# A change to a kernel

A Trainium2 kernel in raw Bass. Each change is traced through the code before it is run; then its result is given, and at the end why.

## The inputs

From the reference program:

~~~python
kernel_name = 'mk_adj_preln_d2_adj_r2_05ae72'
_drawn_inputs = setup_inputs
def setup_inputs(seed: int=0):
    np.random.seed(seed)
    _w = jnp.asarray
    def _rec_inputs():
        import jax
        import jax.numpy as jnp
        _gk = jax.random.key(seed)
        x = -0.0005207 + 1.001 * jax.random.normal(jax.random.fold_in(_gk, 1), (4096, 128), jnp.float32)
        _a = jax.random.bernoulli(jax.random.fold_in(_gk, 2), 0.00195312, (4096, 4096))
        _a = jnp.logical_or(_a, jnp.swapaxes(_a, -1, -2))
        _a = jnp.logical_or(_a, jnp.eye(4096, dtype=bool))
        _af = _a.astype(jnp.float32)
        _af = _af * jax.random.uniform(jax.random.fold_in(_gk, 3), (4096, 4096), jnp.float32, 0.05, 1)
        adj = _af
        return (x, adj)
    x, adj = _rec_inputs()
    def _L0_gnn_setup():
        import jax, jax.numpy as jnp
        import numpy as np
        N = 4096
        F_IN = 128
        F_OUT = 128
        key = jax.random.key(seed)
        k1, k2, k3, k4 = jax.random.split(key, 4)
        return {'input': jax.random.normal(k1, (N, F_IN), dtype=jnp.float32), 'adj': jax.random.uniform(k2, (N, N), dtype=jnp.float32), 'weight': jax.random.normal(k3, (F_IN, F_OUT), dtype=jnp.float32) * (1.0 / np.sqrt(F_OUT)), 'bias': jax.random.normal(k4, (F_OUT,), dtype=jnp.float32) * (1.0 / np.sqrt(F_OUT))}
    _L0_gnn_all = _L0_gnn_setup()
    _L0_gnn_in = {k: v for k, v in _L0_gnn_all.items() if k in ('weight', 'bias')}
    del _L0_gnn_all
    def _L1_gnn_setup():
        import jax, jax.numpy as jnp
        import numpy as np
        N = 4096
        D = 128
        CUTOFF = 1.0
        MU = 1.0
        SIGMA = 0.5
        def sensitivity(r, mu, sigma):
            return jnp.exp(-(1.0 / r - 1.0 / mu) ** 2 / (2.0 * sigma * sigma))
        key = jax.random.key(seed)
        k_z, k_d, k_w = jax.random.split(key, 3)
        z = jax.random.normal(k_z, (N, D), dtype=jnp.float32)
        dist_matrix = jax.random.uniform(k_d, (N, N), dtype=jnp.float32) * 2.0 + 0.05
        W = jax.random.normal(k_w, (D, D), dtype=jnp.float32)
        B = jnp.zeros((D,), dtype=jnp.float32)
        return {'z': z, 'dist_matrix': dist_matrix, 'W': W, 'B': B}
    _L1_gnn_all = _L1_gnn_setup()
    _L1_gnn_in = {k: v for k, v in _L1_gnn_all.items() if k in ('W', 'B')}
    del _L1_gnn_all
    return {'x': x, 'adj': adj, 'L0_gnn_weight': _L0_gnn_in['weight'], 'L0_gnn_bias': _L0_gnn_in['bias'], 'L1_gnn_W': _L1_gnn_in['W'], 'L1_gnn_B': _L1_gnn_in['B']}
def setup_inputs(seed=0):
    import zlib
    import numpy as np
    out = dict(_drawn_inputs(seed))
    spreads = {'L1_gnn_B': (0.0, 0.388)}
    factors = {}
    for name, (base, spread) in spreads.items():
        noise = np.random.default_rng([zlib.crc32(name.encode()), seed]).standard_normal(out[name].shape)
        drawn = base * np.exp(spread * noise) if base else spread * noise
        out[name] = jnp.asarray(drawn.astype(out[name].dtype))
    for name, factor in factors.items():
        out[name] = (out[name] * factor).astype(out[name].dtype)
    return out
~~~

## The kernel

This version passes the check below.

~~~python
import concourse.bass as bass
from concourse import mybir
from contextlib import ExitStack
P = 128
Q = 4
R = P // Q
N = 4096
D = 128
QCOLS = N // Q
KB = N // P
SUB = 4
SLAB = SUB * P
SLABS = N // SLAB
CHUNKS = 4
CCOLS = QCOLS // CHUNKS
KC = KB // CHUNKS
GROUPS = SLAB // R
ROW = GROUPS * CCOLS
PIECE = ROW // 2
PASSES = 3
MADE_IN = (((3, 1), (1, 1)), ((0, 1), (1, 0), (2, 1)), ((0, 0), (2, 0), (3, 0)))
BUFFERS = 3
KEPT = MADE_IN[0] + MADE_IN[1]
EPS = 1e-5
TINY = 2.0 ** -60
def graph_layers(nc, x, adj, w0, b0, w1, b1, out):
    f32 = mybir.dt.float32
    ALU, ACT, AX = mybir.AluOpType, mybir.ActivationFunctionType, mybir.AxisListType
    made = nc.dram_tensor("edge_weights", [SLABS, 1 + len(KEPT), P, PIECE], f32, kind="Internal").ap()
    made_at = {half: 1 + i for i, half in enumerate(KEPT)}
    cols_v = adj.rearrange("(s g r) (q c n) -> q g c r s n", g=SLABS, r=R, q=Q, c=CHUNKS)
    x_v = x.rearrange("(q t r) f -> q r t f", q=Q, r=R)
    out_v = out.rearrange("(q t g r) f -> q g r t f", q=Q, g=SLABS, t=SUB)
    ctx = ExitStack()
    with ctx:
        def sb(name, shape, dt=f32):
            return ctx.enter_context(nc.sbuf_tensor(name, shape, dt))
        def pb(name, shape):
            return ctx.enter_context(nc.psum_tensor(name, shape, f32))
        def sem(name):
            return ctx.enter_context(nc.semaphore(name))
        chunk = [sb(f"chunk{c}", [P, ROW]) for c in range(CHUNKS)]
        chunk_t = [sb(f"chunk_t{n}", [P, KC, SLAB]) for n in range(2)]
        odds = [sb(f"odds{n}", [P, PIECE]) for n in range(BUFFERS)]
        recip = [sb(f"recip{n}", [P, PIECE]) for n in range(BUFFERS)]
        tokens = sb("tokens", [P, KB, D])
        support = sb("support", [P, KB, D])
        message = sb("message", [P, KB, D])
        weight = [sb("weight0", [P, D]), sb("weight1", [P, D])]
        bias = [sb("bias0", [P, D]), sb("bias1", [P, D])]
        ident = sb("ident", [P, P])
        tiny = sb("tiny", [P, 1])
        fold = message[:, 0:Q, :]
        row_part = message[:, Q:2 * Q, :].rearrange("p c (g s) -> p c g s", g=SLABS)
        row_sum = message[:, 2 * Q, :]
        degree = sb("degree", [P, KB])
        dinv = sb("dinv", [P, KB])
        dtmp = sb("dtmp", [P, KB])
        dlog = sb("dlog", [P, KB])
        mean = sb("mean", [P, SUB])
        var = sb("var", [P, SUB])
        vlog = sb("vlog", [P, SUB])
        rstd = sb("rstd", [P, SUB])
        rtmp = sb("rtmp", [P, SUB])
        centred = sb("centred", [P, SUB, D])
        hidden = sb("hidden", [P, SUB, D])
        hidden_t = sb("hidden_t", [P, SLAB])
        acc_t = sb("acc_t", [P, SLAB])
        result = sb("result", [P, SUB, D])
        acc = pb("acc", [P, SLAB])
        hbank = pb("hbank", [P, SLAB])
        xbank = pb("xbank", [P, SUB, D])
        inputs_in = sem("inputs_in")
        loaded = [[sem(f"loaded{c}_{h}") for h in range(2)] for c in range(CHUNKS)]
        constants = sem("constants")
        summed = sem("summed")
        parts_added = sem("parts_added")
        folded = sem("folded")
        dve_step = sem("dve_step")
        var_ready = sem("var_ready")
        rstd_seed = sem("rstd_seed")
        small_log = sem("small_log")
        hidden_ready = sem("hidden_ready")
        hidden_turned = sem("hidden_turned")
        hidden_t_ready = sem("hidden_t_ready")
        projected = sem("projected")
        support_raw = sem("support_raw")
        degree_ready = sem("degree_ready")
        dinv_seed = sem("dinv_seed")
        support_ready = sem("support_ready")
        bias_added = sem("bias_added")
        turned = sem("turned")
        multiplied = sem("multiplied")
        acc_out = sem("acc_out")
        acc_turned = sem("acc_turned")
        x1_kept = sem("x1_kept")
        message_ready = sem("message_ready")
        masked = sem("masked")
        complemented = sem("complemented")
        squared = sem("squared")
        ln_done = sem("ln_done")
        inverted = sem("inverted")
        divided = [sem(f"divided{r}") for r in range(BUFFERS)]
        weighed = sem("weighed")
        spilled = [sem(f"spilled{r}") for r in range(BUFFERS)]
        result_ready = sem("result_ready")
        stored = sem("stored")
        block = ctx.enter_context(nc.Block())
        def pieces(t):
            return len(MADE_IN[t])
        def number(piece):
            t, g, r = piece
            return SLABS * sum(pieces(u) for u in range(t)) + pieces(t) * g + r
        def before(t, g, j, lag):
            g, r = g + (t == PASSES - 1) + (j - lag) // pieces(t), (j - lag) % pieces(t)
            if not isinstance(g, int) or 0 <= g < SLABS:
                return t, g, r
            if g >= SLABS or t == 1:
                return None
            return 1, SLABS + g, r
        def started(t, g, j):
            return before(t, g, j, 0)
        def uses(piece):
            t, g, r = piece
            return g + 1 + SLABS * sum(r < pieces(u) for u in range(t))
        def previous(piece):
            t, g, r = piece
            if not isinstance(g, int) or g > 0:
                return t, g - 1, r
            if t == 0 or r >= pieces(t - 1) and t == 1:
                return None
            return t - 1, SLABS - 1, r
        POOL_DIVIDES = ((1, 0), (1, 1), (1, 2), (0, 1), (2, 1))
        def wait_divided(eng, piece):
            eng.wait_ge(divided[piece[2]], uses(piece))
        def wait_spilled(eng, piece):
            eng.wait_ge(spilled[piece[2]], 16 * uses(piece))
        def divide(eng, piece):
            r = piece[2]
            eng.wait_ge(inverted, number(piece) + 1)
            eng.wait_ge(complemented, number(piece) + 1)
            eng.tensor_tensor(odds[r][:, :], odds[r][:, :], recip[r][:, :], ALU.mult).then_inc(divided[r], 1)
        def source(piece):
            c, h = MADE_IN[piece[0]][piece[2]]
            return chunk[c][:, h * PIECE:(h + 1) * PIECE]
        def wait(eng, s, value):
            if not isinstance(value, int) or value > 0:
                eng.wait_ge(s, value)
        def of_slab(t, g):
            tiles = t.rearrange("p (t g) ... -> p g t ...", g=SLABS)
            return tiles[:, g] if isinstance(g, int) else tiles[:, bass.ds(g, 1)].squeeze(1)
        def per_row(t):
            return t.unsqueeze(2).to_broadcast([P, SUB, D])
        def at(view, g, *rest):
            if isinstance(g, int):
                return view[(g,) + rest]
            return view[(bass.ds(g, 1),) + rest].squeeze(0)
        LOAD, KEPT_LOAD = Q * 16, 16
        def quarter(t, q):
            return t[q * R:(q + 1) * R]
        def load(t, g, c, h):
            half = chunk[c][:, h * PIECE:(h + 1) * PIECE]
            if t == PASSES - 1 and (c, h) in KEPT:
                i = KEPT.index((c, h))
                wait_spilled(nc.sync, (0, g, i) if i < pieces(0) else (1, g, i - pieces(0)))
                nc.sync.dma_start(half, at(made, g, made_at[c, h])).then_inc(loaded[c][h], 16)
                return
            for q in (2, 0, 3, 1):
                dst = quarter(half, q).rearrange("r (s n) -> r s n", n=CCOLS)
                nc.sync.dma_start(dst, at(cols_v[q], g, c, slice(None), slice(h * GROUPS // 2, (h + 1) * GROUPS // 2)))\
                  .then_inc(loaded[c][h], 16)
        def wait_loaded(eng, t, g, c, h):
            each = KEPT_LOAD if t == PASSES - 1 and (c, h) in KEPT else LOAD
            eng.wait_ge(loaded[c][h], LOAD * SLABS * t + each * (g + 1))
        SUM_ORDER = (0, 3, 1, 2)
        def slot_summed(eng, g, c):
            eng.wait_ge(summed, CHUNKS * g + SUM_ORDER.index(c) + 1)
        def slot_turned(eng, t, g, c):
            eng.wait_ge(turned, CHUNKS * ((t - 1) * SLABS + g) + c + 1)
        def slot_masked(eng, piece):
            eng.wait_ge(masked, number(piece) + 1)
        @block.sync
        def _(sp):
            def load_inputs():
                for q in range(Q):
                    sp.dma_start(quarter(tokens, q), x_v[q]).then_inc(inputs_in, 16)
                sp.dma_start(weight[0][:, :], w0).then_inc(inputs_in, 16)
                sp.dma_start(weight[1][:, :], w1).then_inc(inputs_in, 16)
                for n, b in enumerate((b0, b1)):
                    sp.dma_start(bias[n][:, :], b.rearrange("(o f) -> o f", o=1).to_broadcast([P, D]))\
                      .then_inc(inputs_in, 16)
            for n, c in enumerate(SUM_ORDER):
                load(0, 0, c, 0)
                load(0, 0, c, 1)
                if n == 0:
                    load_inputs()
            def after_sums(g, t, to):
                slot_summed(sp, g, 0)
                load(t, to, 0, 0)
                load(t, to, 0, 1)
                slot_masked(sp, (0, g, 0))
                load(t, to, 3, 0)
                load(t, to, 3, 1)
                slot_masked(sp, (0, g, 1))
                load(t, to, 1, 0)
                load(t, to, 1, 1)
                slot_summed(sp, g, 2)
                load(t, to, 2, 0)
                load(t, to, 2, 1)
            def after_first(g, t, to):
                for c in range(CHUNKS):
                    slot_turned(sp, 1, g, c)
                    if c == 3:
                        load(t, to, c, 0)
                        load(t, to, c, 1)
                    else:
                        made_h = MADE_IN[1][c][1]
                        load(t, to, c, 1 - made_h)
                        slot_masked(sp, (1, g, c))
                        load(t, to, c, made_h)
            def store(g):
                sp.wait_ge(result_ready, g + 1)
                for q in range(Q):
                    sp.dma_start(at(out_v[q], g), quarter(result, q)).then_inc(stored, 16)
            def after_second(g):
                inside = not isinstance(g, int)
                for r, c in enumerate((0, 2, 3)):
                    if inside or 0 <= g < SLABS - 1:
                        slot_turned(sp, 2, g, c)
                        load(2, g + 1, c, 1)
                    if inside or g < SLABS - 2:
                        slot_masked(sp, (2, g + 1, r))
                        load(2, g + 2, c, 0)
                    if r == 0 and (inside or 0 <= g < SLABS - 1):
                        slot_turned(sp, 2, g, 1)
                        load(2, g + 1, 1, 0)
                        load(2, g + 1, 1, 1)
            with sp.Fori(0, SLABS - 1) as g:
                after_sums(g, 0, g + 1)
            after_sums(SLABS - 1, 1, 0)
            with sp.Fori(0, SLABS - 1) as g:
                after_first(g, 1, g + 1)
            after_first(SLABS - 1, 2, 0)
            after_second(-1)
            after_second(0)
            with sp.Fori(1, SLABS - 2) as g:
                after_second(g)
                store(g - 1)
            after_second(SLABS - 2)
            for g in range(SLABS - 3, SLABS):
                store(g)
            sp.wait_ge(stored, Q * 16 * SLABS)
        @block.gpsimd
        def _(pool):
            pool.memset(tiny[:, :], TINY).then_inc(constants, 1)
            pool.memset(ident[:, :], 0.0).then_inc(constants, 1)
            pool.wait_ge(constants, 2)
            pool.affine_select(out=ident[:, :], in_=ident[:, :], compare_op=ALU.not_equal, fill=1.0, base=0,
                               pattern=[[-1, P]], channel_multiplier=1).then_inc(constants, 1)
            pool.memset(fold[:, :, :], 0.0).then_inc(constants, 1)
            pool.wait_ge(constants, 4)
            for q in range(Q):
                pool.affine_select(out=fold[:, 0, 0:R], in_=fold[:, 0, 0:R], compare_op=ALU.not_equal, fill=1.0,
                                   base=-q * R, pattern=[[-1, R]], channel_multiplier=1).then_inc(constants, 1)
                pool.wait_ge(constants, 5 + q)
            for o in range(1, Q):
                pool.tensor_copy(fold[:, o, o * R:(o + 1) * R], fold[:, 0, 0:R]).then_inc(constants, 1)
            def square(piece):
                a = odds[piece[2]][:, :]
                pool.wait_ge(masked, number(piece) + 1)
                if previous(piece):
                    wait_divided(pool, previous(piece))
                pool.tensor_tensor(recip[piece[2]][:, :], a, a, ALU.mult).then_inc(squared, 1)
            def beat(turn, g, j):
                piece, last = started(turn, g, j), before(turn, g, j, 1)
                if piece:
                    square(piece)
                if last and (last[0], last[2]) in POOL_DIVIDES:
                    divide(pool, last)
            def beats(turn, g):
                for j in range(pieces(turn)):
                    beat(turn, g, j)
            def pass1(g):
                for j in range(pieces(0)):
                    square((0, g, j))
                for j in range(pieces(0)):
                    if (0, j) in POOL_DIVIDES:
                        divide(pool, (0, g, j))
            pass1(0)
            with pool.Fori(1, SLABS) as g:
                pass1(g)
            pool.wait_ge(inputs_in, 8 * 16)
            pool.wait_ge(hidden_ready, SLABS)
            pool.tensor_tensor(tokens[:, :, :], tokens[:, :, :],
                               bias[0][:, :].unsqueeze(1).to_broadcast([P, KB, D]), ALU.add).then_inc(bias_added, 1)
            beats(1, 0)
            with pool.Fori(1, SLABS) as g:
                beats(1, g)
            beats(2, -1)
            with pool.Fori(0, SLABS - 1) as g:
                beats(2, g)
            beats(2, SLABS - 1)
        @block.tensor
        def _(pe):
            def turn_hidden(n):
                pe.wait_ge(hidden_ready, n + 1)
                wait(pe, hidden_t_ready, n)
                for s in range(SUB):
                    last = pe.transpose(hbank[:, bass.ts(s, P)], hidden[:, s, :], ident[:, :])
                last.then_inc(hidden_turned, 1)
            def project(n, w):
                pe.wait_ge(hidden_t_ready, n + 1)
                for s in range(SUB):
                    last = pe.matmul(xbank[:, s, :], hidden_t[:, bass.ts(s, P)], weight[w][:, :], start=True, stop=True)
                last.then_inc(projected, 1)
            def turn_acc(n):
                pe.wait_ge(acc_out, n + 1)
                for s in range(SUB):
                    last = pe.transpose(xbank[:, s, :], acc_t[:, bass.ts(s, P)], ident[:, :])
                last.then_inc(acc_turned, 1)
            def multiply(turn, g, k):
                c, kc = divmod(k, KC)
                if k == 0:
                    wait(pe, acc_out, turn * SLABS + g)
                    pe.wait_ge((support_ready, message_ready)[turn], SLABS)
                if kc == 0:
                    pe.wait_ge(turned, CHUNKS * (turn * SLABS + g) + c + 1)
                pe.matmul(acc[:, :], (support, message)[turn][:, k, :], chunk_t[c % 2][:, kc, :], start=k == 0,
                          stop=k == KB - 1).then_inc(multiplied, 1)
            def slab(turn, g, finish):
                n = turn * SLABS + g
                for k in range(KB):
                    if finish == "message" and k == 3 * KC:
                        project(SLABS + n - 1, 1)
                    multiply(turn, g, k)
                    if finish and k == 0:
                        if finish == "message":
                            pe.wait_ge(support_raw, SLABS)
                            wait(pe, message_ready, n - 1)
                        else:
                            pe.wait_ge(message_ready, SLABS)
                            wait(pe, result_ready, n - SLABS - 1)
                        turn_acc(n - 1)
                    if finish == "message" and k == 2 * KC + 2:
                        turn_hidden(SLABS + n - 1)
            pe.wait_ge(constants, 8 + Q - 1)
            pe.wait_ge(inputs_in, 8 * 16)
            turn_hidden(0)
            project(0, 0)
            with pe.Fori(1, SLABS) as g:
                turn_hidden(g)
                pe.wait_ge(support_raw, g)
                project(g, 0)
            pe.wait_ge(parts_added, 1)
            for o in range(Q):
                last = pe.matmul(acc[:, 0:KB], fold[:, o, :], row_sum.rearrange("p (g o t) -> p o t g", o=Q, t=SUB)[:, o],
                                 start=o == 0, stop=o == Q - 1)
            last.then_inc(folded, 1)
            slab(0, 0, None)
            with pe.Fori(1, SLABS) as g:
                slab(0, g, "message")
            pe.wait_ge(message_ready, SLABS - 1)
            turn_acc(SLABS - 1)
            turn_hidden(2 * SLABS - 1)
            project(2 * SLABS - 1, 1)
            slab(1, 0, None)
            with pe.Fori(1, SLABS) as g:
                slab(1, g, "result")
            pe.wait_ge(result_ready, SLABS - 1)
            turn_acc(2 * SLABS - 1)
        @block.scalar
        def _(act):
            def norm_seed(n, step):
                act.wait_ge(var_ready, n + 1)
                act.activation(vlog[:, :], var[:, :], ACT.Ln).then_inc(small_log, 1)
                act.wait_ge(small_log, step + 1)
                act.activation(rstd[:, :], vlog[:, :], ACT.Exp, scale=-0.5).then_inc(rstd_seed, 1)
            def relu_hidden(n):
                act.wait_ge(hidden_turned, n + 1)
                wait(act, projected, n)
                act.activation(hidden_t[:, :], hbank[:, :], ACT.Relu).then_inc(hidden_t_ready, 1)
            def copy_acc(n):
                act.wait_ge(multiplied, KB * (n + 1))
                wait(act, acc_turned, n)
                act.activation(acc_t[:, :], acc[:, :], ACT.Copy).then_inc(acc_out, 1)
            def copy_support(g):
                act.wait_ge(projected, g + 1)
                act.activation(of_slab(support, g), xbank[:, :, :], ACT.Copy).then_inc(support_raw, 1)
            act.preload_act_table_set("natural_log_exp_and_others")
            def complement(piece):
                t = odds[piece[2]]
                act.wait_ge(squared, number(piece) + 1)
                act.activation(t[:, :], t[:, :], ACT.Square, bias=1.0, scale=-1.0).then_inc(complemented, 1)
            def log(piece):
                t = recip[piece[2]]
                act.wait_ge(squared, number(piece) + 1)
                act.activation(t[:, :], t[:, :], ACT.Ln, bias=tiny[:, :]).then_inc(ln_done, 1)
            def invert(piece):
                t = recip[piece[2]]
                act.wait_ge(ln_done, number(piece) + 1)
                act.activation(t[:, :], t[:, :], ACT.Exp, scale=-1.0).then_inc(inverted, 1)
            def gaussian(piece):
                t = odds[piece[2]]
                wait_divided(act, piece)
                act.activation(t[:, :], t[:, :], ACT.Exp, scale=-2.0).then_inc(weighed, 1)
            def spill(piece):
                turn, g, r = piece
                act.wait_ge(weighed, number(piece) + 1)
                act.dma_start(at(made, g, made_at[MADE_IN[turn][r]]), odds[r][:, :]).then_inc(spilled[r], 16)
            def beat(t, g, j, after={}, gaussian_first=False):
                p1, p2, p3 = (before(t, g, j, lag) for lag in (1, 2, 3))
                if p3 and p3[0] < 2:
                    spill(p3)
                steps = ((log, p1), (invert, p1), (complement, p1), (gaussian, p2))
                for step, piece in (steps[3:] + steps[:3] if gaussian_first else steps):
                    if piece:
                        step(piece)
                    if step in after:
                        after[step]()
            def pass1(g):
                first, second = (0, g, 0), (0, g, 1)
                norm_seed(g, g)
                log(first)
                invert(first)
                complement(first)
                log(second)
                invert(second)
                complement(second)
                gaussian(first)
                relu_hidden(g)
                spill(first)
                gaussian(second)
                copy_support(g)
                spill(second)
            with act.Fori(0, SLABS) as g:
                pass1(g)
            act.wait_ge(degree_ready, 1)
            act.activation(dlog[:, :], degree[:, :], ACT.Ln).then_inc(small_log, 1)
            act.wait_ge(small_log, SLABS + 1)
            act.activation(dinv[:, :], dlog[:, :], ACT.Exp, scale=-0.5).then_inc(dinv_seed, 1)
            def slab(t, g, done):
                last_message = isinstance(g, int) and g < 0
                n = SLABS - 1 if last_message else (t - 1) * SLABS + g - 1
                after = {j: {} for j in range(pieces(t))}
                if "sum" in done:
                    after[0][log if t == 2 and not last_message else complement] = lambda: copy_acc(n)
                if "norm" in done:
                    after[1][complement] = lambda: norm_seed(SLABS + n, SLABS + n + 1)
                    after[1 if last_message else 2][gaussian if last_message else complement] = lambda: relu_hidden(SLABS + n)
                for j in range(pieces(t)):
                    beat(t, g, j, after[j], t == 2 and j == 2)
            slab(1, 0, ())
            with act.Fori(1, SLABS) as g:
                slab(1, g, ("sum", "norm"))
            slab(2, -1, ("sum", "norm"))
            slab(2, 0, ())
            with act.Fori(1, SLABS - 1) as g:
                slab(2, g, ("sum",))
            slab(2, SLABS - 1, ("sum",))
            copy_acc(2 * SLABS - 1)
        @block.vector
        def _(dve):
            NORM_STEPS = 9
            MIX_STEPS = 3
            DEGREE_STEPS = 4
            PASS2 = NORM_STEPS * SLABS + DEGREE_STEPS
            def link(base, j, ins):
                ins.then_inc(dve_step, 1)
                dve.wait_ge(dve_step, base + j)
            def norm_var(base, n, rows):
                link(base, 1, dve.reduce_sum(mean[:, :], rows, axis=AX.X))
                link(base, 2, dve.tensor_scalar(mean[:, :], mean[:, :], 1.0 / D, None, ALU.mult))
                link(base, 3, dve.tensor_tensor(centred[:, :, :], rows, per_row(mean[:, :]), ALU.subtract))
                wait(dve, hidden_turned, n)
                link(base, 4, dve.tensor_tensor(hidden[:, :, :], centred[:, :, :], centred[:, :, :], ALU.mult))
                link(base, 5, dve.reduce_sum(var[:, :], hidden[:, :, :], axis=AX.X))
                dve.tensor_scalar(var[:, :], var[:, :], 1.0 / D, EPS, ALU.mult, ALU.add).then_inc(var_ready, 1)
            def norm_out(base, n):
                dve.wait_ge(rstd_seed, n + 1)
                link(base, 6, dve.tensor_tensor(rtmp[:, :], rstd[:, :], rstd[:, :], ALU.mult))
                link(base, 7, dve.tensor_tensor(rtmp[:, :], rtmp[:, :], var[:, :], ALU.mult))
                link(base, 8, dve.tensor_scalar(rtmp[:, :], rtmp[:, :], -0.5, 1.5, ALU.mult, ALU.add))
                link(base, 9, dve.tensor_tensor(rstd[:, :], rstd[:, :], rtmp[:, :], ALU.mult))
                dve.tensor_tensor(hidden[:, :, :], centred[:, :, :], per_row(rstd[:, :]), ALU.mult)\
                   .then_inc(hidden_ready, 1)
            def row_sums(g, c):
                wait_loaded(dve, 0, g, c, 0)
                wait_loaded(dve, 0, g, c, 1)
                out = row_part[:, c, g] if isinstance(g, int) else row_part[:, c, bass.ds(g, 1)].squeeze(1)
                dve.reduce_sum(out, chunk[c][:, :].rearrange("p (s n) -> p s n", s=GROUPS), axis=AX.X).then_inc(summed, 1)
            def turn_chunk(t, g, c):
                n = CHUNKS * ((t - 1) * SLABS + g) + c
                wait(dve, multiplied, KC * (n - 1))
                for h in range(2):
                    if t == 2 and (c, h) in MADE_IN[2]:
                        piece = (2, g, MADE_IN[2].index((c, h)))
                        dve.wait_ge(weighed, number(piece) + 1)
                        src = odds[piece[2]]
                    else:
                        wait_loaded(dve, t, g, c, h)
                        src = chunk[c][:, h * PIECE:(h + 1) * PIECE]
                    for o in range(2):
                        dst = chunk_t[c % 2][:, :, :].rearrange("p k (t o r) -> p o t k r", t=SUB, o=Q)[:, 2 * h + o]
                        last = dve.transpose(dst, src[:, o * (PIECE // 2):(o + 1) * (PIECE // 2)]
                                             .rearrange("p (t k r) -> p t k r", t=SUB, k=KC))
                last.then_inc(turned, 1)
            def mask(piece):
                t, g, r = piece
                c, h = MADE_IN[t][r]
                if t == 0:
                    slot_summed(dve, g, c)
                elif t == 1:
                    slot_turned(dve, 1, g, c)
                else:
                    wait_loaded(dve, 2, g, c, h)
                last = previous(piece)
                if last and last[0] < 2:
                    wait_spilled(dve, last)
                elif last:
                    slot_turned(dve, 2, last[1], MADE_IN[2][r][0])
                a = source(piece)
                dve.scalar_tensor_tensor(odds[r][:, :], a, 1.0, a, ALU.is_lt, ALU.mult).then_inc(masked, 1)
            def mix(n):
                base = PASS2 + (MIX_STEPS + NORM_STEPS) * n
                dve.wait_ge(acc_turned, n + 1)
                link(base, 1, dve.tensor_tensor(centred[:, :, :], xbank[:, :, :], of_slab(support, n), ALU.add))
                link(base, 2, dve.tensor_tensor(centred[:, :, :], centred[:, :, :], per_row(of_slab(dinv, n)), ALU.mult))
                link(base, 3, dve.tensor_tensor(result[:, :, :], of_slab(tokens, n), centred[:, :, :], ALU.add))
                norm_var(base + MIX_STEPS, SLABS + n, result[:, :, :])
                dve.tensor_copy(of_slab(tokens, n), result[:, :, :]).then_inc(x1_kept, 1)
            def give_message(n):
                dve.wait_ge(projected, SLABS + n + 1)
                dve.tensor_tensor(of_slab(message, n), xbank[:, :, :],
                                  bias[1][:, :].unsqueeze(1).to_broadcast([P, SUB, D]), ALU.add)\
                   .then_inc(message_ready, 1)
            def give_result(n):
                dve.wait_ge(acc_turned, SLABS + n + 1)
                wait(dve, stored, Q * 16 * n)
                dve.tensor_tensor(result[:, :, :], xbank[:, :, :], of_slab(tokens, n), ALU.add)\
                   .then_inc(result_ready, 1)
            def end_beat(turn, g, j):
                last = before(turn, g, j, 1)
                if last and (last[0], last[2]) not in POOL_DIVIDES:
                    divide(dve, last)
            def pass1(g):
                base = NORM_STEPS * g
                row_sums(g, 0)
                if isinstance(g, int):
                    dve.wait_ge(inputs_in, 8 * 16)
                norm_var(base, g, of_slab(tokens, g))
                row_sums(g, 3)
                mask((0, g, 0))
                row_sums(g, 1)
                mask((0, g, 1))
                row_sums(g, 2)
                norm_out(base, g)
                for j in range(pieces(0)):
                    if (0, j) not in POOL_DIVIDES:
                        divide(dve, (0, g, j))
            pass1(0)
            with dve.Fori(1, SLABS) as g:
                pass1(g)
            base = NORM_STEPS * SLABS
            dve.wait_ge(summed, CHUNKS * SLABS)
            dve.reduce_sum(row_sum, row_part.rearrange("p c g s -> p (g s) c"), axis=AX.X).then_inc(parts_added, 1)
            turn_chunk(1, 0, 0)
            dve.wait_ge(folded, 1)
            dve.tensor_scalar(degree[:, :], acc[:, 0:KB], 1.0, None, ALU.add).then_inc(degree_ready, 1)
            turn_chunk(1, 0, 1)
            mask((1, 0, 0))
            dve.wait_ge(dinv_seed, 1)
            link(base, 1, dve.tensor_tensor(dtmp[:, :], dinv[:, :], dinv[:, :], ALU.mult))
            link(base, 2, dve.tensor_tensor(dtmp[:, :], dtmp[:, :], degree[:, :], ALU.mult))
            link(base, 3, dve.tensor_scalar(dtmp[:, :], dtmp[:, :], -0.5, 1.5, ALU.mult, ALU.add))
            link(base, 4, dve.tensor_tensor(dinv[:, :], dinv[:, :], dtmp[:, :], ALU.mult))
            dve.wait_ge(support_raw, SLABS)
            for g in range(SLABS):
                dve.tensor_tensor(of_slab(support, g), of_slab(support, g), per_row(of_slab(dinv, g)), ALU.mult)\
                   .then_inc(support_ready, 1)
            dve.wait_ge(support_ready, SLABS)
            end_beat(1, 0, 0)
            def slab1(g, from_beat=0):
                if from_beat == 0:
                    turn_chunk(1, g, 0)
                    mask((1, g, 0))
                    if not (isinstance(g, int) and g < 2):
                        give_message(g - 2)
                    turn_chunk(1, g, 1)
                    mix(g - 1)
                    end_beat(1, g, 0)
                mask((1, g, 1))
                turn_chunk(1, g, 2)
                if from_beat == 0:
                    norm_out(PASS2 + (MIX_STEPS + NORM_STEPS) * (g - 1) + MIX_STEPS, SLABS + g - 1)
                end_beat(1, g, 1)
                mask((1, g, 2))
                turn_chunk(1, g, 3)
                end_beat(1, g, 2)
            slab1(0, from_beat=1)
            dve.wait_ge(bias_added, 1)
            slab1(1)
            with dve.Fori(2, SLABS) as g:
                slab1(g)
            base = PASS2 + (MIX_STEPS + NORM_STEPS) * (SLABS - 1) + MIX_STEPS
            mask((2, 0, 0))
            give_message(SLABS - 2)
            mix(SLABS - 1)
            end_beat(2, -1, 0)
            norm_out(base, 2 * SLABS - 1)
            mask((2, 0, 1))
            end_beat(2, -1, 1)
            give_message(SLABS - 1)
            mask((2, 0, 2))
            turn_chunk(2, 0, 0)
            end_beat(2, -1, 2)
            def slab2(g):
                for j in range(pieces(2)):
                    if j > 0 or not (isinstance(g, int) and g == 0):
                        turn_chunk(2, g, j if j == 0 else j + 1)
                    if started(2, g, j):
                        mask(started(2, g, j))
                    if j == 0:
                        turn_chunk(2, g, 1)
                    if j == 1 and not (isinstance(g, int) and g == 0):
                        give_result(g - 1)
                    end_beat(2, g, j)
            slab2(0)
            dve.wait_ge(x1_kept, SLABS)
            with dve.Fori(1, SLABS - 1) as g:
                slab2(g)
            slab2(SLABS - 1)
            give_result(SLABS - 1)
_INS = ['x', 'adj', 'L0_gnn_weight', 'L0_gnn_bias', 'L1_gnn_W', 'L1_gnn_B']
_OUTS = [((N, D), 'float32')]
def kernel(**inputs):
    import numpy as _np
    import concourse.bacc as _bacc
    from concourse import mybir as _mybir
    from concourse.bass_utils import run_bass_kernel_spmd as _run
    nc = _bacc.Bacc("TRN2", target_bir_lowering=False, num_devices=1)
    arrays, args = {}, []
    for name in _INS:
        a = _np.ascontiguousarray(inputs[name])
        arrays[f"in_{name}_dram"] = a
        args.append(nc.dram_tensor(f"in_{name}_dram", a.shape, _mybir.dt.from_np(a.dtype), kind="ExternalInput").ap())
    for i, (shape, dtype) in enumerate(_OUTS):
        dt = _mybir.dt.from_np(_np.dtype(dtype))
        args.append(nc.dram_tensor(f"out_{i}_dram", shape, dt, kind="ExternalOutput").ap())
    graph_layers(nc, *args)
    r = _run(nc, [arrays], core_ids=[0])
    return r.results[0]["out_0_dram"]
~~~

## The check

Each version is built for the chip and then run in the instruction-level simulator with its race detector on. The run must end, and the outputs must be finite and agree with the reference within bounds. A version can fail by a data race, a semaphore race, a deadlock, NaN or inf, wrong values, a read of memory that it has not written, or a refusal by the build. The simulator fills memory that was never written with NaN and refuses most reads of bytes that still belong to an earlier tile.

## Change 1, to the kernel above

~~~diff
--- before.py
+++ after.py
@@ -448,7 +448,7 @@
                     after[1][complement] = lambda: norm_seed(SLABS + n, SLABS + n + 1)
                     after[1 if last_message else 2][gaussian if last_message else complement] = lambda: relu_hidden(SLABS + n)
                 for j in range(pieces(t)):
-                    beat(t, g, j, after[j], t == 2 and j == 2)
+                    beat(t, g, j, after[j], t == 2 and j != 1)
             slab(1, 0, ())
             with act.Fori(1, SLABS) as g:
                 slab(1, g, ("sum", "norm"))
~~~

### Trace

1. One hunk, in the scalar engine's `slab`: the last argument of `beat` goes from `t == 2 and j == 2` to `t == 2 and j != 1`. So `gaussian_first` is newly true at t=2, j=0. That moves `gaussian(p2)` (odds, `weighed`, wait on `divided`) ahead of `log`, `invert`, `complement` of p1 and ahead of the attached `copy_acc`. No buffer, bank, shape or semaphore is added.

2. Pieces at j=0, t=2. `before` gives g+1+(0-lag)//3. Lag 1 is (2,g,2), lag 2 is (2,g,1), lag 3 is (2,g,0). For g=-1 they map to (1,7,2), (1,7,1), (1,7,0). For g=7 the first two are (2,7,2) and (2,7,1). New order for g from 1 to 7: gaussian(2,g,1), log(2,g,2), copy_acc(8+g-1), invert, complement. For g=-1: spill(1,7,0), gaussian(1,7,1), log, invert, complement, copy_acc(7).

3. Does the early gaussian touch what its new neighbours touch? It rewrites `odds[1]`; log and invert use `recip[2]`, complement uses `odds[2]`, copy_acc uses `acc` and `acc_t`. All disjoint. Its own guard, `wait_divided(act, piece)`, travels with it, and the divide itself waits on `inverted` and `complemented` for that piece. No byte loses its ordering.

4. Do the counters keep their meaning? `weighed` is raised only by ACT, one gaussian per beat, p2 advancing by one per beat: (1,7,1), (1,7,2), (2,0,0), (2,0,1) and so on. The order is unchanged, so `number(piece) + 1` still identifies the piece. `inverted`, `complemented`, `ln_done` keep their order too. The Trainium skill's PSUM page calls ScalarE's queue strict FIFO, and these are completion increments on that engine.

5. Can the gaussian now block work that its divide needs? Middle trip g=3: gaussian(2,3,1) needs the Pool divide, since (2,1) is in `POOL_DIVIDES`. Pool does it in beats(2,2), j=2, after square((2,3,2)). That square needs masked (2,3,2) and divided (2,2,2).

6. masked (2,3,2) comes from DVE slab2(2), j=2, after turn_chunk(2,2,3). Earlier DVE needs from ACT: inverted and complemented of (2,2,2) in ACT beat (2,2,0); the same of (2,3,0) in beat (2,2,1); weighed (2,2,1) in beat (2,2,0) and (2,2,2) in beat (2,2,1). All precede ACT beat (2,3,0). The divide needs complement(2,3,1), in beat (2,2,2), also earlier.

7. Does that chain need copy_acc(10), now behind the gaussian? turn_chunk(2,2,3) has n=43 and waits for `multiplied` 8*42=336: slab 2's chunks 0 and 1. PE slab(1,2) starts on acc_out 10, which is copy_acc(9), in ACT beat (2,2,0). give_result(1) in slab2(2) needs acc_turned 10, turn_acc(9), again copy_acc(9). copy_acc(10) is needed only by PE slab(1,3). No cycle here.

8. Loads for that chain: (2,3,3,0) is issued in after_second(1) behind slot_masked(2,2,2); kept halves wait for slot_turned of the slab before and for old spills. A preceding store waits for results from earlier DVE slabs. None waits for ACT beat (2,3,0).

9. First trip g=-1: gaussian(1,7,1) needs Pool beats(1,7), j=2: square((1,7,2)), then the divide. masked (1,7,2) follows turn_chunk(1,7,2) and norm_out for 14, whose norm_seed sits in ACT beat (1,7,1); spilled (1,6,2) is issued at the start of beat (1,7,2). copy_acc(6) is in beat (1,7,0). mix(7), which needs copy_acc(7), comes after mask(1,7,2) on DVE. Closed.

10. g=0: gaussian(2,0,1) needs masked (2,0,2), after give_message(7). That needs relu_hidden(15), in ACT beat (2,-1,1), and spilled (1,7,2), issued in beat (2,-1,2). Both are earlier. Last trip g=7: the Pool divide is in beats(2,6), the last trip of its loop; masked (2,7,2) is in slab2(6). p1 is (2,7,2), a real piece, and at j=1 p1 becomes None as before.

11. Forecast: a pass. The riskiest point is the gaussian holding copy_acc back; it closes because `wait(pe, acc_out, turn * SLABS + g)` asks only for the previous slab's copy on the path to the divide. Arithmetic is unchanged.

Verdict before the run: it passes the check (chance of passing: 96 in 100).

### Result

The version passed the check.

## Why change 1 passed

A near version deadlocked:

~~~text
DeadlockException: Deadlock detected!
simulate(): machine quiescent with 10 timeline(s) still parked — deadlock:
  Core 0: ACT waits for PE, PE waits for DVE, DVE waits for ACT.
  The program has branches, so an instruction said to be still to come may never run.
  Core 0: ACT is stuck at I-1400 (EventSemaphore, just before kernel.py:381): hidden_turned (Sem118) is 15 and must be >= 16. PE I-1100 (Matmult, kernel.py:309) would add 1, but comes 4 instructions after I-1096, where PE is stuck.
[cut]
~~~

From that version to this one:

~~~diff
--- before.py
+++ after.py
@@ -449,5 +449,5 @@
                     after[1 if last_message else 2][gaussian if last_message else complement] = lambda: relu_hidden(SLABS + n)
                 for j in range(pieces(t)):
-                    beat(t, g, j, after[j], t == 2)
+                    beat(t, g, j, after[j], t == 2 and j != 1)
             slab(1, 0, ())
             with act.Fori(1, SLABS) as g:
~~~

The place most likely to break is ACT's `slab(2, -1, ("sum", "norm"))` at j=1. There `after[1]` hangs `norm_seed(15)` on `complement` and `relu_hidden(15)` on `gaussian`. `relu_hidden(15)` waits for `hidden_turned` 16. PE's `turn_hidden(15)` gives that after `hidden_ready` 16, which DVE's `norm_out` gives only after `rstd_seed` 16, from `norm_seed(15)` itself. On one in-order ACT queue the seed must therefore come first.

`t == 2 and j != 1` keeps j=1 in the plain order: log, invert, complement with the seed, then gaussian with the relu.

The near version's bare `t == 2` put gaussian and its relu first. Its message fits: ACT is stuck with `hidden_turned` at 15 needing 16, in a ring ACT, PE, DVE, ACT. The waits inside PE and DVE are cut; they are likely `hidden_ready` and `rstd_seed`.

At j=0 the move is safe. The gaussian's divide needs only earlier ACT beats. The delayed `copy_acc` is not on the path to it, since PE's slab needs the previous copy.

The deciding rule, that an ACT wait must not precede the ACT step that feeds it, comes from the code's waits and is confirmed by the message.

On a chip. No chip run of this version is shown, and a pass in the simulator leaves that open.

The trace in hindsight. Steps 5 to 7 decided it: they follow the early gaussian's divide back to ACT beats already issued and to copy_acc(9), not copy_acc(10). The recount agrees: turn_chunk(2,2,3) has n=43 and waits for 8*42=336, which is 320 plus two chunks of 8. Steps 9 and 10 do the same for the first and last trips.

One harmless slip is in step 8: "A preceding store waits for results". On that trip no store precedes `after_second(1)`; the first, store(0), follows it.

The pass settles the doubt about holding copy_acc back in the simulator. The trace did not discuss why j=1 is left out, which the near version's run shows; that beat was unchanged here.

To carry over. When a step is moved within an in-order engine queue, move its attached callbacks with it on paper too, and check in every beat that no callback's wait depends, through other engines, on a step now queued behind it.
